# A change to a kernel

A Trainium2 kernel in raw Bass for eight cores. Each change is traced through the code before it is run; then its result is given, and at the end why.

## The inputs

From the reference program:

~~~python
kernel_name = 'mk_prb_d1_jaxref_2048_7b3ef3'
def setup_inputs(seed: int = 0):
    np.random.seed(seed)
    _w = jnp.asarray
    def _L0_attn_setup():
        import jax, jax.numpy as jnp
        import numpy as np
        import math
        HIDDEN = 2048
        HEADS = 16
        HEAD_DIM = HIDDEN // HEADS
        MAX_SEQ = 2048
        BATCH = 2
        SEQ = 2048
        def _rope_tables(seq_len, dim):
            inv_freq = 1.0 / 10000.0 ** (np.arange(0, dim, 2, dtype=np.float32) / dim)
            t = np.arange(seq_len, dtype=np.float32)
            freqs = np.einsum('i,j->ij', t, inv_freq)
            emb = np.concatenate([freqs, freqs], axis=-1)
            return (jnp.asarray(np.cos(emb)), jnp.asarray(np.sin(emb)))
        def _rotate_half(t):
            t1, t2 = (t[..., :t.shape[-1] // 2], t[..., t.shape[-1] // 2:])
            return jnp.concatenate([-t2, t1], axis=-1)
        key = jax.random.key(seed)
        ks = jax.random.split(key, 5)
        s = 1.0 / math.sqrt(HIDDEN)
        x = jax.random.normal(ks[0], (BATCH, SEQ, HIDDEN), dtype=jnp.float32)
        Wq = jax.random.normal(ks[1], (HIDDEN, HIDDEN), dtype=jnp.float32) * s
        Wk = jax.random.normal(ks[2], (HIDDEN, HIDDEN), dtype=jnp.float32) * s
        Wv = jax.random.normal(ks[3], (HIDDEN, HIDDEN), dtype=jnp.float32) * s
        Wo = jax.random.normal(ks[4], (HIDDEN, HIDDEN), dtype=jnp.float32) * s
        return {'x': x, 'Wq': Wq, 'Wk': Wk, 'Wv': Wv, 'Wo': Wo}
    _L0_attn_in = _L0_attn_setup()
    def _L0_ffn_setup():
        import jax, jax.numpy as jnp
        import numpy as np
        B, L, D = (2, 1024, 2048)
        E, K = (8, 2)
        H, HS = (1408, 2816)
        key = jax.random.key(seed)
        ks = jax.random.split(key, 9)
        s = 0.02
        return {'x': jax.random.normal(ks[0], (B, L, D), dtype=jnp.float32), 'gate_w': jax.random.normal(ks[1], (E, D), dtype=jnp.float32) * s, 'w_gate': jax.random.normal(ks[2], (E, D, H), dtype=jnp.float32) * s, 'w_up': jax.random.normal(ks[3], (E, D, H), dtype=jnp.float32) * s, 'w_down': jax.random.normal(ks[4], (E, H, D), dtype=jnp.float32) * s, 'shgate_w': jax.random.normal(ks[5], (D,), dtype=jnp.float32) * s, 'shw_gate': jax.random.normal(ks[6], (D, HS), dtype=jnp.float32) * s, 'shw_up': jax.random.normal(ks[7], (D, HS), dtype=jnp.float32) * s, 'shw_down': jax.random.normal(ks[8], (HS, D), dtype=jnp.float32) * s}
    _L0_ffn_in = _L0_ffn_setup()
    _d = {
        "L0_attn_x": _L0_attn_in["x"],
        "L0_attn_Wq": _L0_attn_in["Wq"],
        "L0_attn_Wk": _L0_attn_in["Wk"],
        "L0_attn_Wv": _L0_attn_in["Wv"],
        "L0_attn_Wo": _L0_attn_in["Wo"],
        "L0_ffn_gate_w": _L0_ffn_in["gate_w"],
        "L0_ffn_w_gate": _L0_ffn_in["w_gate"],
        "L0_ffn_w_up": _L0_ffn_in["w_up"],
        "L0_ffn_w_down": _L0_ffn_in["w_down"],
        "L0_ffn_shgate_w": _L0_ffn_in["shgate_w"],
        "L0_ffn_shw_gate": _L0_ffn_in["shw_gate"],
        "L0_ffn_shw_up": _L0_ffn_in["shw_up"],
        "L0_ffn_shw_down": _L0_ffn_in["shw_down"],
    }
    _x0 = _d["L0_attn_x"]
    _d["L0_attn_x"] = jax.random.normal(jax.random.fold_in(jax.random.key(seed), 1), (8, 2048, 2048), dtype=_x0.dtype)
    del _x0
    return _d
~~~

## The kernel

This version passes the check below. Parts that the changes do not touch are left out, as marked.

~~~python
import math
from contextlib import ExitStack
import numpy as np
import concourse.bass as bass
import concourse.mybir as mybir
from concourse.bass_utils import run_bass_kernel_spmd
F32 = mybir.dt.float32
BF16 = mybir.dt.bfloat16
I32 = mybir.dt.int32
AF = mybir.ActivationFunctionType
ALU = mybir.AluOpType
AX = mybir.AxisListType
S = 2048
D = 2048
DC = 16
TC = 16
NH = 16
QB = 1024
NST = 24
HM = 1408
HMC = 11
HS = 2816
HSC = 22
WROW = DC * HM
BLOCKS = []
# ... lines 26 to 30 left out
NBLK = len(BLOCKS)
NSLOT = 4992
NCHUNK = NSLOT // 128
HCOL = ((0, 512), (512, 1024), (1024, HM))
def ngrp(b):
    return HMC if BLOCKS[b][2] > 1 else 3
B_SHIFT = 24.0
SCALE = 1.0 / math.sqrt(128.0)
LN_EPS = 1e-5
PIH = math.pi / 2.0
def chunk(s):
    q0, cc = (0, s) if s < 8 else (QB, s - 8)
    return q0, cc, max(0, cc * 128 - q0)
def pieces(d0):
    return [(d0, 512), (512, QB)] if d0 < 512 else [(d0, QB)]
def moves(h, s):
    out = []
    if h % 4 == 0 and h < 12:
        for a, j in ((0, 4), (2, 5), (12, 6), (14, 7)):
            if a <= s < a + 2:
                out += [("v", h + j, (s - a) * 2), ("v", h + j, (s - a) * 2 + 1)]
    if h + 2 < NH:
        if 8 <= s < 12:
            out.append(("k", h + 2, s - 8))
        if 16 <= s < 20:
            out.append(("q", h + 2, s - 16))
    return out
def sums(h, s):
    if s in (1, 2) and h > 0:
        return (h - 1, 1, s - 1)
    if s in (9, 10) and h < NH:
        return (h, 0, s - 9)
    return None
def half(h, s):
    if s < 16:
        return (("kq"[s // 8], h + 1, s % 8 // 2), s % 2) if h + 1 < NH else None
    return (("v", h // 4 + 1, (h % 4) * 4 + (s - 16) // 2), s % 2) if h < 12 else None
def turned(h, s):
    if s % 2 and 3 <= s < 19 and h + 1 < NH:
        return ("kq"[(s - 3) // 8], h + 1, (s - 3) % 8 // 2)
    return None
FIRST = (("k", 0), ("q", 0), ("v", 0), ("v", 1), ("v", 2), ("v", 3))
# ... lines 73 to 94 left out
        self.tp = {}
# ... lines 96 to 110 left out
        self.mm = {}
# ... lines 112 to 173 left out
def build_program():
    n = Count()
    tp = n.tp
    nc = bass.Bass("TRN2", target_bir_lowering=False)
    x_d = nc.dram_tensor("x", [S, D], F32, kind="ExternalInput").ap()
    wq_d = nc.dram_tensor("L0_attn_Wq", [D, D], F32, kind="ExternalInput").ap()
    wk_d = nc.dram_tensor("L0_attn_Wk", [D, D], F32, kind="ExternalInput").ap()
    wv_d = nc.dram_tensor("L0_attn_Wv", [D, D], F32, kind="ExternalInput").ap()
    wo_d = nc.dram_tensor("L0_attn_Wo", [D, D], F32, kind="ExternalInput").ap()
    gw_d = nc.dram_tensor("L0_ffn_gate_w", [8, D], F32, kind="ExternalInput").ap()
    wg_d = nc.dram_tensor("L0_ffn_w_gate", [8, D, HM], F32, kind="ExternalInput").ap()
    wu_d = nc.dram_tensor("L0_ffn_w_up", [8, D, HM], F32, kind="ExternalInput").ap()
    wd_d = nc.dram_tensor("L0_ffn_w_down", [8, HM, D], F32, kind="ExternalInput").ap()
    sgw_d = nc.dram_tensor("L0_ffn_shgate_w", [D], F32, kind="ExternalInput").ap()
    swg_d = nc.dram_tensor("L0_ffn_shw_gate", [D, HS], F32, kind="ExternalInput").ap()
    swu_d = nc.dram_tensor("L0_ffn_shw_up", [D, HS], F32, kind="ExternalInput").ap()
    swd_d = nc.dram_tensor("L0_ffn_shw_down", [HS, D], F32, kind="ExternalInput").ap()
    out_d = nc.dram_tensor("out", [S, D], F32, kind="ExternalOutput").ap()
    xn_d = nc.dram_tensor("xn_s", [S, D], BF16, kind="Internal").ap()
    apre_d = nc.dram_tensor("apre_s", [NH, 128, S], BF16, kind="Internal").ap()
    sh_d = nc.dram_tensor("sh_s", [S, D], BF16, kind="Internal").ap()
    tok_d = nc.dram_tensor("tok_s", [NSLOT, 1], I32, kind="Internal").ap()
    y_d = nc.dram_tensor("y_s", [NSLOT, D], BF16, kind="Internal").ap()
    gb_d = nc.dram_tensor("gate_s", [8 * 128, WROW], BF16, kind="Internal").ap()
    ub_d = nc.dram_tensor("up_s", [8 * 128, WROW], BF16, kind="Internal").ap()
    db_d = nc.dram_tensor("down_s", [8 * 128, WROW], BF16, kind="Internal").ap()
    st = ExitStack()
    def sb(name, shape, dtype):
        return st.enter_context(nc.sbuf_tensor(name, shape, dtype))
    def sem(name):
        return st.enter_context(nc.semaphore(name))
    BIG = sb("BIG", [128, 98304], BF16)
    cosT = sb("cosT", [128, 2048], BF16)
    sinS = sb("sinS", [128, 2048], BF16)
# ... lines 208 to 211 left out
    gstage = sb("gstage", [128, 2048], BF16)
# ... lines 213 to 225 left out
    PS_S = st.enter_context(nc.psum_tensor("PS_S", [128, QB], F32))
    PS_V = st.enter_context(nc.psum_tensor("PS_V", [128, QB], F32))
    PF = [st.enter_context(nc.psum_tensor("PF%d" % i, [128, 512], F32)) for i in range(4)]
    PB = [PF[2][:, :], PF[3][:, :], PS_S[:, 0:512], PS_S[:, 512:1024], PS_V[:, 0:512], PS_V[:, 512:1024]]
    PM = [PS_S[:, 0:512], PS_S[:, 512:1024], PS_V[:, 0:512], PS_V[:, 512:1024], PF[0][:, :], PF[1][:, :]]
    def half16(bank):
        return bank.bitcast(BF16)[:, 0:512]
# ... lines 233 to 235 left out
    def ar(a, b):
        return BIG[:, A0 + a:A0 + b]
    def xnt(dc, t0, t1):
        return BIG[:, dc * 2048 + t0: dc * 2048 + t1]
    xnt_3d = BIG[:, 0:32768].rearrange("p (c q) -> p c q", c=16, q=2048)
    WT = {"k": ar(0, 2048), "q": ar(2048, 4096)}
    WvT = ar(4096, 12288)
    WvT_3d = WvT.rearrange("p (c u) -> p c u", c=16, u=512)
    V = [ar(12288, 20480), ar(20480, 28672)]
# ... lines 245 to 265 left out
    def stage(w, j):
        if w != "v":
            return w, j + 1 if j == 0 else j + 2
        if j < 2:
            return j, 1
        if j < 4:
            return "kq"[j - 2], 2
        return j % 2, j // 2
    RT = ar(60416, 63488).bitcast(F32)
    ROFF = {}
# ... lines 276 to 283 left out
    def rv(name):
        o, w = ROFF[name]
        return RT[:, o:o + w]
    def rv3(name):
        return rv(name).rearrange("p (t e) -> p t e", e=8)
# ... lines 289 to 309 left out
    def sh(hc, c0, c1):
        return ar(shoff[hc] + c0, shoff[hc] + c1)
    def sdw(q, hc):
        if q % 2 == 0:
            return sdslot[0][0][:, hc * 512:(hc + 1) * 512]
        if hc < 20:
            return sdslot[1][0][:, hc * 512:(hc + 1) * 512]
        return sdslot[1][1][:, (hc - 20) * 512:(hc - 19) * 512]
    RG = BIG[:, 0:22528]
    RU = ar(20480, 43008)
    RD = ar(43008, 65536)
    xb = BIG[:, 22528:30720]
    xb_3d = xb.rearrange("p (c q) -> p c q", c=16, q=512)
    hT = ar(0, 5632)
    hT_3d = hT.rearrange("p (c q) -> p c q", c=HMC, q=512)
    hrow = ar(9728, 11136)
    yst = [ar(5632, 7680), ar(7680, 9728)]
    xg = [ar(12288 + k * 2048, 14336 + k * 2048) for k in range(4)] + [BIG[:, 30720:32768], cosT[:, :], sinS[:, :],
                                                                       gstage[:, :]]
    won = [BIG[:, k * 2048:(k + 1) * 2048] for k in range(11)] + [ar(12288 + k * 2048, 14336 + k * 2048) for k in range(4)]
    won.append(BIG[:, 22528:24576])
    woT_3d = ar(20480, 53248).rearrange("p (c o) -> p c o", c=16, o=2048)
    apg = [BIG[:, 24576:32768]] + [BIG[:, k * 8192:(k + 1) * 8192] for k in range(3)]
    xsum = [ar(o, o + 4096).bitcast(F32) for o in (0, 4096, 8192, 53248)]
    shl = [ar(12288, 14336), ar(14336, 16384)]
    yg1 = [ar(57344, 59392), ar(59392, 61440)]
    yg2 = [ar(61440, 63488), ar(63488, 65536)]
    const_pool = sem("const_pool")
    const_dve = sem("const_dve")
    const_act = sem("const_act")
    tab = sem("tab")
# ... lines 341 to 366 left out
    ap_st = [sem("ap_st0"), sem("ap_st1")]
# ... lines 368 to 374 left out
    mm = sem("mm")
    bk_ev = [sem("bk_ev%d" % i) for i in range(6)]
    tp_done = sem("tp_done")
    tp_ev = [sem("tp_evD"), sem("tp_evA")]
    sg_ld = [sem("sg_ld0"), sem("sg_ld1")]
    su_ld = [sem("su_ld0"), sem("su_ld1")]
    sd_ld = [sem("sd_ld0"), sem("sd_ld1")]
    sh_st = [sem("sh_st%d" % i) for i in range(8)]
    xg_ld = [sem("xg_ld%d" % i) for i in range(8)]
    rg_ld, ru_ld, rd_ld = sem("rg_ld"), sem("ru_ld"), sem("rd_ld")
    y_st = [sem("y_st0"), sem("y_st1")]
    wo_ld = sem("wo_ld")
    apg_ld = [sem("apg_ld%d" % i) for i in range(4)]
    xs_ld = [sem("xs_ld%d" % i) for i in range(4)]
    sh_ld = [sem("sh_ld0"), sem("sh_ld1")]
    yg_ld = [sem("yg_ld0"), sem("yg_ld1")]
    comb = sem("comb")
    out_st = [sem("out_st%d" % i) for i in range(4)]
    LAST_WO = tp["wo", TC - 1, 3]
    NTAB = 2 + 6 * 11
    RT_MASK, RT_END = 14, 91
    def masks(t):
        return sum(1 for u in range(t % NST + 1) if chunk(u)[1] * 128 >= chunk(u)[0]) + t // NST * 16
    def adds(t):
        return t + 1 + t // NST * 2 + (t % NST >= 7) + (t % NST == 23)
    def nsum(h, qb, i):
        return h * 4 + qb * 2 + i
    def pg_read(eng, key):
        i = n.pg[key]
        eng.wait_ge(pg_ev[i % 6], i // 6 + 1)
    def sg_read(eng, key):
        i = n.sg[key]
        eng.wait_ge(sg_ev[i % 2], i // 2 + 1)
    def hg_read(eng, key):
        i = n.hg[key]
        eng.wait_ge(hg_ev[i % 2], i // 2 + 1)
    def slice_moved(eng, w, j):
        for g in range(4):
            (pg_read if (w, j, g) in n.pg else sg_read)(eng, (w, j, g))
    def slice_read(eng, w, j):
        if (w, j, 3) in n.pg:
            eng.wait_ge(pg_mm, n.pg[w, j, 3] + 1)
        else:
            eng.wait_ge(sg_mm, n.sg[w, j, 3] + 1)
    def slice_place(w, j, g):
        if w == "v":
            return WvT_3d[:, g * 4:(g + 1) * 4, j % 4 * 128:(j % 4 + 1) * 128]
        return WT[w][:, g * 512:(g + 1) * 512]
    def quad(src):
        return src.rearrange("p (c u) -> p c u", c=4, u=128)
    def evicted(eng, g):
        if g % 2:
            eng.wait_ge(tp_ev[1], g // 2 + 1)
            eng.wait_ge(tp_ev[0], g // 2 + 1)
        else:
            eng.wait_ge(tp_ev[0], g // 2 + 1)
            if g:
                eng.wait_ge(tp_ev[1], g // 2)
    def bank(i):
        return PM[i % 6]
    def bank_free(eng, i):
        if i >= 6:
            eng.wait_ge(bk_ev[i % 6], i // 6)
    def bank_read(eng, i):
        eng.wait_ge(bk_ev[i % 6], i // 6 + 1)
    def banks_read(eng, i):
        for j in range(max(0, i - 5), i + 1):
            bank_read(eng, j)
    def moved(b, j):
        if b + 1 == NBLK:
            return []
        t = [tp["x", b + 1, c, g] for c in range(BLOCKS[b + 1][2]) for g in range(4)]
        m = BLOCKS[b][2] * 4
        if m == 4:
            return t if j < 0 else []
        return t[j * len(t) // m:(j + 1) * len(t) // m]
    x_of = {tp["x", b, c, g]: (b, c, g) for b in range(NBLK) for c in range(BLOCKS[b][2]) for g in range(4)}
    def prog_gpsimd(g):
        g.iota(io_j[:], pattern=[[1, 128]], base=0, channel_multiplier=0).then_inc(const_pool, 1)
        g.iota(io_i[:], pattern=[[0, 128]], base=0, channel_multiplier=1).then_inc(const_pool, 1)
        g.dma_start(out=gstage[0:8, :], in_=gw_d).then_inc(gate_ld[0], 16)
        g.dma_start(out=gstage[8:9, :], in_=sgw_d.rearrange("(o d) -> o d", o=1)).then_inc(gate_ld[1], 16)
        def load_w(w, j):
            sl = stage(w, j)[0]
            g.dma_start(out=stg[sl], in_=wsrc[w][j * 128:(j + 1) * 128, :]).then_inc(w_ld[sl], 16)
# ... lines 460 to 469 left out
        L = 1
        while L < S - 1:
            w = min(L, S - 1 - L)
            g.wait_ge(tab, nt)
            g.tensor_scalar(out=rsc[0][0:64, 0:w], in0=cosF[0:64, 1:1 + w], scalar1=cosF[0:64, L:L + 1],
                            scalar2=None, op0=ALU.mult).then_inc(tab, 1)
            g.tensor_scalar(out=rsc[1][0:64, 0:w], in0=sinF[0:64, 1:1 + w], scalar1=sinF[0:64, L:L + 1],
                            scalar2=None, op0=ALU.mult).then_inc(tab, 1)
            g.wait_ge(tab, nt + 2)
            g.tensor_tensor(out=cosF[0:64, L + 1:L + 1 + w], in0=rsc[0][0:64, 0:w],
# ... lines 480 to 523 left out
        def casts_done(i):
            for j in (i - 1, i):
                g.wait_ge(cast[j % 2], 16 * (j // 2 + 1))
# ... lines 527 to 531 left out
        for h in range(NH):
# ... lines 533 to 547 left out
            if h == 14:
# ... lines 549 to 552 left out
                for tc in range(TC):
                    for sl in (slot1, slot2):
                        g.indirect_dma_start(
                            out=tok_d, out_offset=bass.IndirectOffsetOnAxis(ap=sl[:, tc:tc + 1], axis=0),
                            in_=tokid[:, tc:tc + 1], in_offset=None).then_inc(tok_s, 16)
                g.wait_ge(tok_s, 16 * 2 * TC)
                with nc.allow_non_contiguous_dma(reason="one table of 23 KB"):
# ... lines 560 to 565 left out
        def load_sd(q):
            src = swd_d[:, q * 512:(q + 1) * 512].rearrange("(c p) d -> p c d", p=128)
            if q == 0:
                for i in range(2):
                    g.wait_ge(ap_st[i], 16 * NH // 2)
            if q == 1:
                g.wait_ge(mm, n.mm["su", HSC - 1, 3] + 1)
# ... lines 573 to 575 left out
            if q % 2 == 0:
                g.dma_start(out=sdslot[0][0].rearrange("p (c d) -> p c d", d=512), in_=src).then_inc(sd_ld[0], 16)
            else:
                g.dma_start(out=sdslot[1][0].rearrange("p (c d) -> p c d", d=512), in_=src[:, 0:20, :]
# ... lines 580 to 600 left out
        def gather_x(b):
            for c in range(BLOCKS[b][2]):
                k = n.ch[b, c]
                if k >= 8:
                    pb, pc = [p for p in n.ch if n.ch[p] == k - 8][0]
                    g.wait_ge(tp_done, tp["x", pb, pc, 3] + 1)
                t = BLOCKS[b][1] // 128 + c
                g.indirect_dma_start(out=xg[k % 8], out_offset=None, in_=xn_d,
                                     in_offset=bass.IndirectOffsetOnAxis(ap=tix[:, t:t + 1], axis=0)).then_inc(xg_ld[k % 8], 16)
        def load_expert(b, table, dst, s):
            k = BLOCKS[b][0]
            g.indirect_dma_start(out=dst, out_offset=None, in_=table,
                                 in_offset=bass.IndirectOffsetOnAxis(ap=wix[:, k:k + 1], axis=0)).then_inc(s, 16)
# ... lines 614 to 635 left out
        for b in range(1, NBLK):
# ... lines 637 to 640 left out
            g.wait_ge(mm, n.mm["u", b - 1, ngrp(b - 1) - 1] + 1)
            load_expert(b, ub_d, RU, ru_ld)
            g.wait_ge(mm, n.mm["d", b - 1, BLOCKS[b - 1][2] * 4 - 1] + 1)
            load_expert(b, db_d, RD, rd_ld)
        g.wait_ge(mm, n.mm["g", NBLK - 1, HMC - 1] + 1)
        for k in range(TC):
            if k == 15:
                g.wait_ge(mm, n.mm["u", NBLK - 1, HMC - 1] + 1)
            g.dma_start(out=won[k], in_=wo_d[k * 128:(k + 1) * 128, :]).then_inc(wo_ld, 16)
        g.wait_ge(mm, n.mm["d", NBLK - 1, 15] + 1)
        for i in range(2):
            g.wait_ge(y_st[i], 16 * ((NCHUNK + 1 - i) // 2))
        for tc in range(TC):
            if tc >= 2:
                g.wait_ge(comb, 3 * (tc - 2) + 2)
# ... lines 656 to 658 left out
    def prog_sync(s):
# ... lines 660 to 667 left out
        for h in range(NH):
            s.wait_ge(nrm_done, 4 * (h + 1))
            s.dma_start(out=apre_d[h], in_=apre[h % 2]).then_inc(ap_st[h % 2], 16)
        for k in range(4 * TC):
            q, tc = divmod(k, TC)
            bank_read(s, n.mm["sd", q, tc])
            s.dma_start(out=sh_d[tc * 128:(tc + 1) * 128, q * 512:(q + 1) * 512], in_=shst[k % 8]
                        ).then_inc(sh_st[k % 8], 16)
        for b in range(NBLK):
            for c in range(BLOCKS[b][2]):
                k = n.ch[b, c]
                for q in range(4):
                    bank_read(s, n.mm["d", b, c * 4 + q])
                r = BLOCKS[b][1] + c * 128
                s.dma_start(out=y_d[r:r + 128, :], in_=yst[k % 2]).then_inc(y_st[k % 2], 16)
        def load_ap(i):
            s.dma_start(out=apg[i].rearrange("p (c t) -> p c t", c=16),
                        in_=apre_d[:, :, i * 512:(i + 1) * 512].rearrange("c p t -> p c t")).then_inc(apg_ld[i], 16)
        def load_xs(tc):
            s.dma_start(out=xsum[tc % 4], in_=x_d[tc * 128:(tc + 1) * 128, :]).then_inc(xs_ld[tc % 4], 16)
        def load_sh(tc):
            s.dma_start(out=shl[tc % 2], in_=sh_d[tc * 128:(tc + 1) * 128, :]).then_inc(sh_ld[tc % 2], 16)
        for i in range(2):
            s.wait_ge(ap_st[i], 16 * NH // 2)
        s.wait_ge(mm, n.mm["u", NBLK - 1, HMC - 1] + 1)
        load_ap(0)
        for i in range(8):
            s.wait_ge(sh_st[i], 16 * TC // 2)
        s.wait_ge(mm, n.mm["d", NBLK - 1, 15] + 1)
        for tc in range(4):
            load_xs(tc)
        s.wait_ge(tp_done, LAST_WO + 1)
        for tc in range(2):
            load_sh(tc)
        for i in range(1, 4):
            load_ap(i)
        for tc in range(TC):
            for q in range(4):
                bank_read(s, n.mm["o", tc, q])
            s.dma_start(out=out_d[tc * 128:(tc + 1) * 128, :], in_=xsum[tc % 4]).then_inc(out_st[tc % 4], 16)
            if 1 <= tc and tc + 3 < TC:
                s.wait_ge(out_st[(tc - 1) % 4], 16 * ((tc - 1) // 4 + 1))
                load_xs(tc + 3)
# ... lines 711 to 715 left out
    def prog_tensor(t):
        def pg_bank(key):
            i = n.pg[key]
            if i >= 6:
                t.wait_ge(pg_ev[i % 6], i // 6)
            return PB[i % 6]
        def pg_slice(w, j):
            sl, k = stage(w, j)
            t.wait_ge(w_ld[sl], 16 * k)
            for g in range(4):
                b = half16(pg_bank((w, j, g)))
                for i in range(4):
                    m = t.transpose(b[:, i * 128:(i + 1) * 128], stg[sl][:, (g * 4 + i) * 128:(g * 4 + i + 1) * 128],
                                    ident[:])
                m.then_inc(pg_mm, 1)
        def pg_rows(tc):
            t.wait_ge(xn_done, tc + 1)
            for g in range(4):
                b = half16(pg_bank(("ln", tc, g)))
                for i in range(4):
                    m = t.transpose(b[:, i * 128:(i + 1) * 128],
                                    xnsc[tc % 2][:, (g * 4 + i) * 128:(g * 4 + i + 1) * 128], ident[:])
                m.then_inc(pg_mm, 1)
        def pg_rot(w, h, p):
            hg_read(t, (w, h, p))
            t.matmul(pg_bank(("rot", w, h, p)), rotM[:], (raw if w == "k" else rawq)[:, p * 512:(p + 1) * 512],
                     start=True, stop=True).then_inc(pg_mm, 1)
        def product(key, h2=None):
            w, j, p = key
            i = n.hg[key]
# ... lines 746 to 756 left out
        def first_kq(p):
            for tc in range(4 * p, 4 * p + 4):
                for g in range(4):
                    pg_read(t, ("ln", tc, g))
            product(("k", 0, p))
            product(("q", 0, p))
        def first_v(tc):
            for g in range(4):
                pg_read(t, ("ln", tc, g))
            product(("v", 0, tc))
# ... lines 767 to 800 left out
        def sg_bank(key):
            i = n.sg[key]
            if i >= 2:
                t.wait_ge(sg_ev[i % 2], i // 2)
            return PF[2 + i % 2][:, :]
        def scores(k):
            h, s = divmod(k, NST)
            q0, cc, d0 = chunk(s)
            if s == 0:
                t.wait_ge(rope_done, 8 * (h + 1))
            if k:
                t.wait_ge(ex_done, k)
            for a, b in pieces(d0):
                m = t.matmul(PS_S[:, a:b], kT[h % 2][:, cc * 128:(cc + 1) * 128], qT[h % 2][:, q0 + a:q0 + b],
                             start=True, stop=True)
            m.then_inc(sc_done, 1)
# ... lines 817 to 833 left out
        def sum_up(h, qb, i):
            t.wait_ge(add_done, adds(h * NST + (23 if qb else 7)))
            t.matmul(sg_bank(("sum", h, qb, i)), ones_sq[:], accb[:, i * 512:(i + 1) * 512], start=True, stop=True
                     ).then_inc(sg_mm, 1)
# ... lines 838 to 883 left out
        for i in range(2):
            sum_up(NH - 1, 1, i)
        def group6(i, ops):
            bank_free(t, i)
            last = len(ops) - 1
            for k, (w, x) in enumerate(ops):
                m = t.matmul(bank(i)[:, 0:x.shape[1]], w, x, start=(k == 0), stop=(k == last))
            m.then_inc(mm, 1)
        t.wait_ge(ap_done, 2 * NH)
        for i in range(2):
            t.wait_ge(hg_ev[i], len(n.hg) // 2)
# ... lines 895 to 902 left out
        for q in range(4):
            t.wait_ge(sd_ld[q % 2], 16 * (1 + q % 2) * (q // 2 + 1))
            for tc in range(TC):
                group6(n.mm["sd", q, tc], [(sh(hc, tc * 128, (tc + 1) * 128), sdw(q, hc)) for hc in range(HSC)])
        def group(idx, src):
            if idx >= 2:
                t.wait_ge(tp_ev[idx % 2], idx // 2)
            b = half16(PF[2 + idx % 2][:, :])
            for j in range(4):
                m = t.transpose(b[:, j * 128:(j + 1) * 128], src(j), ident[:])
            m.then_inc(tp_done, 1)
        def rows(i):
            b, c, g4 = x_of[i]
            k = n.ch[b, c]
            t.wait_ge(xg_ld[k % 8], 16 * (k // 8 + 1))
            group(i, lambda j: xg[k % 8][:, (g4 * 4 + j) * 128:(g4 * 4 + j + 1) * 128])
# ... lines 919 to 921 left out
        for b in range(NBLK):
# ... lines 923 to 936 left out
            if nch == 1:
                for i in moved(b, -1):
                    rows(i)
                for g in range(3):
                    bank_read(t, n.mm["u", b, g])
                    i = tp["h", b, g]
                    t.wait_ge(tp_ev[i % 2], i // 2)
                    d = half16(PF[2 + i % 2][:, :])
                    for c in range(4 if g < 2 else 3):
                        m = t.transpose(d[:, c * 128:(c + 1) * 128], hrow[:, g * 512 + c * 128:g * 512 + (c + 1) * 128],
                                        ident[:])
                    m.then_inc(tp_done, 1)
                evicted(t, tp["h", b, 2])
            else:
                banks_read(t, n.mm["u", b, HMC - 1])
            for j in range(nch * 4):
                c, q = divmod(j, 4)
                group6(n.mm["d", b, j], [(hT[:, hc * 512 + c * 128:hc * 512 + (c + 1) * 128],
                                          RD[:, hc * D + q * 512:hc * D + (q + 1) * 512]) for hc in range(HMC)])
                for i in moved(b, j):
                    rows(i)
        for k in range(TC):
            t.wait_ge(wo_ld, 16 * TC)
            for g4 in range(4):
                group(tp["wo", k, g4], lambda j: won[k][:, (g4 * 4 + j) * 128:(g4 * 4 + j + 1) * 128])
        evicted(t, LAST_WO)
        for tc in range(TC):
            t.wait_ge(apg_ld[tc // 4], 16)
            for q in range(4):
                a0 = (tc % 4) * 128
                group6(n.mm["o", tc, q], [(apg[tc // 4][:, ic * 512 + a0:ic * 512 + a0 + 128],
                                           woT_3d[:, ic, q * 512:(q + 1) * 512]) for ic in range(DC)])
    def prog_vector(v):
        for i, val in enumerate((-B_SHIFT, LN_EPS, PIH, 0.0)):
            v.memset(cpool[:, i:i + 1], float(val)).then_inc(const_dve, 1)
        v.wait_ge(const_pool, 2)
        v.tensor_tensor(out=ident[:], in0=io_j[:], in1=io_i[:], op=ALU.is_equal).then_inc(const_dve, 1)
        v.tensor_tensor(out=mask128[:], in0=io_j[:], in1=io_i[:], op=ALU.is_ge).then_inc(const_dve, 1)
        v.tensor_tensor(out=tri[:], in0=io_j[:], in1=io_i[:], op=ALU.is_gt).then_inc(const_dve, 1)
        v.tensor_scalar(out=csc[:, 0:128], in0=io_j[:], scalar1=64.0, scalar2=None, op0=ALU.add).then_inc(const_dve, 1)
        v.tensor_scalar(out=csc[:, 128:256], in0=io_j[:], scalar1=-64.0, scalar2=None, op0=ALU.add).then_inc(const_dve, 1)
        v.wait_ge(const_dve, 9)
        v.tensor_tensor(out=csc[:, 256:384], in0=io_i[:], in1=csc[:, 0:128], op=ALU.is_equal).then_inc(const_dve, 1)
# ... lines 980 to 982 left out
        def stats(tc):
            c = tc % 2 * 24
            v.wait_ge(x_ld[tc % 4], 16 * (tc // 4 + 1))
            for b in range(4):
                v.bn_stats(out=lnst[:, c + b * 6:c + (b + 1) * 6], in_=xtile[tc % 4][:, b * 512:(b + 1) * 512]
                           ).then_inc(bn_done, 1)
            v.wait_ge(bn_done, 5 * tc + 4)
            v.bn_aggr(out=lnst[:, 48 + 2 * tc:50 + 2 * tc], in_=lnst[:, c:c + 24]).then_inc(bn_done, 1)
        def nmr(tc):
            v.wait_ge(rstd_done, 2 * tc + 2)
            v.scalar_tensor_tensor(out=lnst[:, 98 + tc:99 + tc], in0=lnst[:, 48 + 2 * tc:49 + 2 * tc], scalar=-1.0,
                                   in1=lnst[:, 82 + tc:83 + tc], op0=ALU.mult, op1=ALU.mult).then_inc(nmr_done, 1)
        def pg_evict(key, dst, src):
            i = n.pg[key]
            v.wait_ge(pg_mm, i + 1)
            v.tensor_copy(out=dst, in_=src).then_inc(pg_ev[i % 6], 1)
        def pg_bank(key):
            return PB[n.pg[key] % 6]
        def pg_slice(w, j):
            for g in (0, 2):
                b = half16(pg_bank((w, j, g)))
                pg_evict((w, j, g), slice_place(w, j, g), quad(b) if w == "v" else b)
        def rope(w, h, p, src, mm_, ev, key, number):
            u = h * 8 + (w == "q") * 4 + p
            if h == 0:
# ... lines 1008 to 1015 left out
            v.wait_ge(mm_, number + 1)
            v.tensor_tensor(out=o, in0=src, in1=sinS[:, c], op=ALU.mult).then_inc(ev, 1)
            v.wait_ge(ev, key)
            v.wait_ge(t1_done, u + 1)
            v.tensor_tensor(out=o, in0=o, in1=t1b[:, c], op=ALU.add).then_inc(rope_done, 1)
        def pg_rot(w, p):
            if w == "k" and p == 0:
                v.wait_ge(rope_ld, 64)
            i = n.pg["rot", w, 0, p]
            rope(w, 0, p, PB[i % 6], pg_mm, pg_ev[i % 6], i // 6 + 1, i)
        def first(tc):
            for g in (0, 2):
                pg_evict(("ln", tc, g), xnt_3d[:, g * 4:(g + 1) * 4, tc * 128:(tc + 1) * 128],
                         quad(half16(pg_bank(("ln", tc, g)))))
            if tc < 6:
                pg_slice(*FIRST[tc])
            if tc in (8, 11, 14):
                pg_rot("k", (tc - 8) // 3)
                pg_rot("q", (tc - 8) // 3)
# ... lines 1035 to 1050 left out
        def rstep(instr):
            nonlocal rd
            rd += 1
            instr.then_inc(rt_dve, 1)
            v.wait_ge(rt_dve, rd)
        def t3(ap):
            return ap.rearrange("p (t e) -> p t e", e=8)
        def over_e(ap):
            return ap.unsqueeze(2).broadcast_to([128, ap.shape[1], 8])
        def over_t(ap, k):
            return ap.unsqueeze(1).broadcast_to([128, k, 8])
        def top(lg, m, mask):
            rstep(v.tensor_reduce(out=m, in_=lg, axis=AX.X, op=ALU.max))
            rstep(v.tensor_tensor(out=r_a, in0=lg, in1=over_e(m), op=ALU.is_ge))
            rstep(v.tensor_tensor(out=r_a, in0=r_a, in1=over_t(rev, TC), op=ALU.mult))
            rstep(v.tensor_reduce(out=r_s, in_=r_a, axis=AX.X, op=ALU.max))
            rstep(v.tensor_tensor(out=mask, in0=r_a, in1=over_e(r_s), op=ALU.is_equal))
# ... lines 1068 to 1095 left out
        def upto_e(src, dst):
            rstep(v.tensor_tensor(out=e8, in0=over_t(src, 8), in1=upto, op=ALU.mult))
            rstep(v.tensor_reduce(out=dst, in_=e8, axis=AX.X, op=ALU.add))
# ... lines 1099 to 1151 left out
        def slots_e():
            rstep(v.tensor_copy(out=pcol, in_=io_i[:, 0:1]))
            for c, o, m in ((c5, 0, 4), (c2, 4, 8), (c1, 12, 8)):
                rstep(v.tensor_tensor(out=e8[:, 0:m, :], in0=over_t(c, m), in1=over_e(io8[:, 0:m]), op=ALU.is_le))
                rstep(v.tensor_reduce(out=tmp8[:, 0:m], in_=e8[:, 0:m, :], axis=AX.X, op=ALU.add))
                rstep(v.tensor_scalar(out=tmp8[:, 0:m], in0=tmp8[:, 0:m], scalar1=7.0, scalar2=128.0, op0=ALU.min,
                                      op1=ALU.mult))
                rstep(v.tensor_scalar(out=wix[:, o:o + m], in0=tmp8[:, 0:m], scalar1=pcol, scalar2=None, op0=ALU.add))
            assert rd == RT_END, rd
        def normed(h, qb, i):
            j = nsum(h, qb, i)
            c = qb * QB + i * 512
            v.wait_ge(ap_done, 2 * h + qb + 1)
            v.wait_ge(rep_done, j + 1)
            v.tensor_tensor(out=apre[h % 2][:, c:c + 512], in0=apre[h % 2][:, c:c + 512], in1=rep[i], op=ALU.mult
                            ).then_inc(nrm_done, 1)
# ... lines 1168 to 1219 left out
        for hc in range(HSC):
            for p in range(4):
                k = hc * 4 + p
                if k == 0:
                    for j in range(2):
                        v.wait_ge(ap_st[j], 16 * NH // 2)
                i = n.mm["su", hc, p]
                bank_read(v, n.mm["sg", hc, p])
# ... lines 1228 to 1230 left out
        for q in range(4):
            for tc in range(TC):
                k = q * TC + tc
                i = n.mm["sd", q, tc]
                if k % 2:
# ... lines 1236 to 1239 left out
                    v.tensor_scalar(out=shst[k % 8], in0=bank(i), scalar1=sgate[:, tc:tc + 1], scalar2=None,
                                    op0=ALU.mult).then_inc(bk_ev[i % 6], 1)
        def evict(idx, dst, src):
            v.wait_ge(tp_done, idx + 1)
            v.tensor_copy(out=dst, in_=src).then_inc(tp_ev[0], 1)
        def rows(i):
            b, c, g4 = x_of[i]
            if i % 2 == 0:
                evict(i, xb_3d[:, g4 * 4:(g4 + 1) * 4, c * 128:(c + 1) * 128],
                      quad(half16(PF[2][:, :])))
        for c in range(BLOCKS[0][2]):
            for g4 in range(4):
                rows(tp["x", 0, c, g4])
        for b in range(NBLK):
            nch = BLOCKS[b][2]
            w = nch * 128
            for k in range(ngrp(b)):
# ... lines 1257 to 1270 left out
            for j in range(nch * 4):
                c, q = divmod(j, 4)
                if j % 2:
                    i = n.mm["d", b, j]
                    k = n.ch[b, c]
                    if k >= 2:
                        v.wait_ge(y_st[k % 2], 16 * (k // 2))
                    v.wait_ge(mm, i + 1)
                    v.tensor_copy(out=yst[k % 2][:, q * 512:(q + 1) * 512], in_=bank(i)).then_inc(bk_ev[i % 6], 1)
                for i in moved(b, j):
                    rows(i)
        for i in range(2):
            v.wait_ge(y_st[i], 16 * ((NCHUNK + 1 - i) // 2))
        for k in range(TC):
            for g4 in range(4):
                i = tp["wo", k, g4]
                if i % 2 == 0:
                    evict(i, woT_3d[:, g4 * 4:(g4 + 1) * 4, k * 128:(k + 1) * 128],
                          quad(half16(PF[2][:, :])))
        for tc in range(TC):
            xt = xsum[tc % 4]
            v.wait_ge(xs_ld[tc % 4], 16 * (tc // 4 + 1))
            v.wait_ge(yg_ld[tc % 2], 32 * (tc // 2 + 1))
            v.scalar_tensor_tensor(out=xt, in0=yg1[tc % 2], scalar=w1[:, tc:tc + 1], in1=xt,
                                   op0=ALU.mult, op1=ALU.add).then_inc(comb, 1)
# ... lines 1296 to 1299 left out
            v.wait_ge(sh_ld[tc % 2], 16 * (tc // 2 + 1))
            v.tensor_tensor(out=xt, in0=xt, in1=shl[tc % 2], op=ALU.add).then_inc(comb, 1)
            v.wait_ge(comb, 3 * tc + 3)
            for q in range(4):
# ... lines 1304 to 1307 left out
    def prog_scalar(s):
# ... lines 1309 to 1315 left out
        def rstd(tc):
            s.wait_ge(bn_done, 5 * tc + 5)
            s.activation(out=lnst[:, 80 + tc % 2:81 + tc % 2], in_=lnst[:, 49 + 2 * tc:50 + 2 * tc], func=AF.Ln,
                         bias=LN_EPS).then_inc(rstd_done, 1)
            s.wait_ge(rstd_done, 2 * tc + 1)
            s.activation(out=lnst[:, 82 + tc:83 + tc], in_=lnst[:, 80 + tc % 2:81 + tc % 2], func=AF.Exp, scale=-0.5
                         ).then_inc(rstd_done, 1)
        def normalize(tc):
            s.wait_ge(nmr_done, tc + 1)
            if tc >= 2:
                s.wait_ge(pg_mm, n.pg["ln", tc - 2, 3] + 1)
                s.wait_ge(xn_st[tc % 2], 16 * (tc // 2))
            s.activation(out=xnsc[tc % 2], in_=xtile[tc % 4], func=AF.Identity, scale=lnst[:, 82 + tc:83 + tc],
                         bias=lnst[:, 98 + tc:99 + tc]).then_inc(xn_done, 1)
        def pg_evict(key, dst, src):
            i = n.pg[key]
            s.wait_ge(pg_mm, i + 1)
            s.copy(out=dst, in_=src).then_inc(pg_ev[i % 6], 1)
        def pg_slice(w, j):
            for g in (1, 3):
                b = half16(PB[n.pg[w, j, g] % 6])
                pg_evict((w, j, g), slice_place(w, j, g), quad(b) if w == "v" else b)
        def hg_evict(key, dst, w=512):
            i = n.hg[key]
            s.wait_ge(hg_mm, i + 1)
            s.activation(out=dst, in_=PF[i % 2][:, 0:w], func=AF.Identity).then_inc(hg_ev[i % 2], 1)
        def raw_piece(w, h, p):
            if h == 0:
# ... lines 1344 to 1357 left out
        def v_tile(G, tc):
            if G == 0 and tc == 8:
                s.wait_ge(xn_done, TC)
            hg_evict(("v", G, tc), V[G % 2][:, tc * 512:(tc + 1) * 512])
        def first(tc):
            for g in (1, 3):
                pg_evict(("ln", tc, g), xnt_3d[:, g * 4:(g + 1) * 4, tc * 128:(tc + 1) * 128],
                         quad(half16(PB[n.pg["ln", tc, g] % 6])))
            if tc < 6:
                pg_slice(*FIRST[tc])
            if tc >= 6:
                v_tile(0, tc - 6)
            if tc in (7, 10, 13):
                raw_piece("k", 0, (tc - 7) // 3)
                raw_piece("q", 0, (tc - 7) // 3)
# ... lines 1373 to 1388 left out
        def exps(k):
            h, st_ = divmod(k, NST)
            d0 = chunk(st_)[2]
            if k >= 3:
                s.wait_ge(pv_done, k - 2)
                s.wait_ge(add_done, adds(k - 3))
            s.wait_ge(sc_done, k + 1)
            s.activation(out=probs[k % 3][:, d0:QB], in_=PS_S[:, d0:QB], func=AF.Exp, scale=SCALE, bias=-B_SHIFT
                         ).then_inc(ex_done, 1)
        def block_out(h, qb):
            s.wait_ge(pv_done, h * NST + (24 if qb else 8))
            if h >= 2 and qb == 0:
                s.wait_ge(ap_st[h % 2], 16 * (h // 2))
            s.activation(out=apre[h % 2][:, qb * QB:(qb + 1) * QB], in_=PS_V[:, :], func=AF.Identity
                         ).then_inc(ap_done, 1)
        def log_sum(h, qb, i):
            j = n.sg["sum", h, qb, i]
            s.wait_ge(sg_mm, j + 1)
            s.activation(out=lnt[i], in_=PF[2 + j % 2][:, :], func=AF.Ln).then_inc(sg_ev[j % 2], 1)
        def reciprocal(h, qb, i):
            k = nsum(h, qb, i)
            sg_read(s, ("sum", h, qb, i))
            if k >= 4:
                s.wait_ge(nrm_done, k - 1)
            elif k >= 2:
                s.wait_ge(nrm_done, k - 1)
            s.activation(out=rep[i], in_=lnt[i], func=AF.Exp, scale=-1.0).then_inc(rep_done, 1)
# ... lines 1416 to 1418 left out
        for k in range(NH * NST):
# ... lines 1420 to 1426 left out
            for w, j, g in moves(h, st_):
                if w != "v" or g % 2:
                    i = n.sg[w, j, g]
                    b = half16(PF[2 + i % 2][:, :])
                    s.wait_ge(sg_mm, i + 1)
                    s.copy(out=slice_place(w, j, g), in_=quad(b) if w == "v" else b).then_inc(sg_ev[i % 2], 1)
            if k and half(*divmod(k - 1, NST)):
                (w, j, p), i = half(*divmod(k - 1, NST))
# ... lines 1435 to 1453 left out
        for hc in range(HSC):
            for p in range(4):
# ... lines 1456 to 1460 left out
                s.activation(out=sgsil[k % 2], in_=bank(i), func=AF.Silu).then_inc(bk_ev[i % 6], 1)
        s.wait_ge(rope_done, 8 * NH)
        s.wait_ge(rt_act, 3)
        for q in range(4):
            for tc in range(TC):
                k = q * TC + tc
                if k % 2 == 0:
# ... lines 1468 to 1471 left out
                    s.activation(out=shst[k % 8], in_=bank(i), func=AF.Identity, scale=sgate[:, tc:tc + 1]
                                 ).then_inc(bk_ev[i % 6], 1)
        def evict(idx, dst, src):
            s.wait_ge(tp_done, idx + 1)
            s.copy(out=dst, in_=src).then_inc(tp_ev[1], 1)
        def rows(i):
            b, c, g4 = x_of[i]
            if i % 2:
                evict(i, xb_3d[:, g4 * 4:(g4 + 1) * 4, c * 128:(c + 1) * 128],
                      quad(half16(PF[3][:, :])))
        for c in range(BLOCKS[0][2]):
            for g4 in range(4):
                rows(tp["x", 0, c, g4])
        for b in range(NBLK):
            nch = BLOCKS[b][2]
            w = nch * 128
            for k in range(ngrp(b)):
# ... lines 1489 to 1501 left out
            for j in range(nch * 4):
                c, q = divmod(j, 4)
                if j % 2 == 0:
                    i = n.mm["d", b, j]
                    k = n.ch[b, c]
                    if k >= 2:
                        s.wait_ge(y_st[k % 2], 16 * (k // 2))
                    s.wait_ge(mm, i + 1)
                    s.activation(out=yst[k % 2][:, q * 512:(q + 1) * 512], in_=bank(i), func=AF.Identity
                                 ).then_inc(bk_ev[i % 6], 1)
                for i in moved(b, j):
                    rows(i)
        for i in range(2):
            s.wait_ge(y_st[i], 16 * ((NCHUNK + 1 - i) // 2))
        for k in range(TC):
            for g4 in range(4):
                i = tp["wo", k, g4]
                if i % 2:
                    evict(i, woT_3d[:, g4 * 4:(g4 + 1) * 4, k * 128:(k + 1) * 128],
                          quad(half16(PF[3][:, :])))
    block = st.enter_context(nc.Block())
    with st:
        block.sync(prog_sync)
        block.tensor(prog_tensor)
        block.vector(prog_vector)
        block.scalar(prog_scalar)
        block.gpsimd(prog_gpsimd)
    return nc
_CACHE = {}
def _get_program():
    if "nc" not in _CACHE:
        _CACHE["nc"] = build_program()
    return _CACHE["nc"]
def kernel(L0_attn_x, L0_attn_Wq, L0_attn_Wk, L0_attn_Wv, L0_attn_Wo,
# ... lines 1536 to 1538 left out
    B = x.shape[0]
# ... lines 1540 to 1559 left out
~~~

## The check

Each version is built for the chip and then run in the instruction-level simulator with its race detector on. The run must end, and the outputs must be finite and agree with the reference within bounds. A version can fail by a data race, a semaphore race, a deadlock, NaN or inf, wrong values, a read of memory that it has not written, or a refusal by the build. The simulator fills memory that was never written with NaN and refuses most reads of bytes that still belong to an earlier tile.

## Change 1, to the kernel above

~~~diff
--- before.py
+++ after.py
@@ -326,12 +326,20 @@
     yst = [ar(5632, 7680), ar(7680, 9728)]
     xg = [ar(12288 + k * 2048, 14336 + k * 2048) for k in range(4)] + [BIG[:, 30720:32768], cosT[:, :], sinS[:, :],
                                                                        gstage[:, :]]
-    won = [BIG[:, k * 2048:(k + 1) * 2048] for k in range(11)] + [ar(12288 + k * 2048, 14336 + k * 2048) for k in range(4)]
-    won.append(BIG[:, 22528:24576])
-    woT_3d = ar(20480, 53248).rearrange("p (c o) -> p c o", c=16, o=2048)
-    apg = [BIG[:, 24576:32768]] + [BIG[:, k * 8192:(k + 1) * 8192] for k in range(3)]
+    won = ([BIG[:, k * 2048:(k + 1) * 2048] for k in range(11)]
+           + [ar(12288 + k * 2048, 14336 + k * 2048) for k in range(4)] + [gstage[:, :]])
     xsum = [ar(o, o + 4096).bitcast(F32) for o in (0, 4096, 8192, 53248)]
-    shl = [ar(12288, 14336), ar(14336, 16384)]
+    shl = [ar(49152, 51200), ar(51200, 53248)]
+    def woT(c, n):
+        a = ar(20480 + c * 2048, 20480 + (c + n) * 2048) if c < 11 else BIG[:, c * 2048:(c + n) * 2048]
+        return a.rearrange("p (c o) -> p c o", o=2048)
+    apg = [None, ar(43008, 47104), BIG[:, 0:8192], BIG[:, 8192:16384], ar(12288, 20480)]
+    def ap_tile(tc, ic):
+        if tc < 2:
+            return (cosT if ic < 8 else sinS)[:, ic % 8 * 256 + tc * 128:ic % 8 * 256 + (tc + 1) * 128]
+        if tc < 4:
+            return apg[1][:, ic * 256 + (tc - 2) * 128:ic * 256 + (tc - 1) * 128]
+        return apg[tc // 4 + 1][:, ic * 512 + tc % 4 * 128:ic * 512 + (tc % 4 + 1) * 128]
     yg1 = [ar(57344, 59392), ar(59392, 61440)]
     yg2 = [ar(61440, 63488), ar(63488, 65536)]
     const_pool = sem("const_pool")
@@ -383,8 +391,8 @@
     xg_ld = [sem("xg_ld%d" % i) for i in range(8)]
     rg_ld, ru_ld, rd_ld = sem("rg_ld"), sem("ru_ld"), sem("rd_ld")
     y_st = [sem("y_st0"), sem("y_st1")]
-    wo_ld = sem("wo_ld")
-    apg_ld = [sem("apg_ld%d" % i) for i in range(4)]
+    wo_ld = [sem("wo_ld%d" % i) for i in range(TC)]
+    apg_ld = [sem("apg_ld%d" % i) for i in range(5)]
     xs_ld = [sem("xs_ld%d" % i) for i in range(4)]
     sh_ld = [sem("sh_ld0"), sem("sh_ld1")]
     yg_ld = [sem("yg_ld0"), sem("yg_ld1")]
@@ -644,9 +652,7 @@
             load_expert(b, db_d, RD, rd_ld)
         g.wait_ge(mm, n.mm["g", NBLK - 1, HMC - 1] + 1)
         for k in range(TC):
-            if k == 15:
-                g.wait_ge(mm, n.mm["u", NBLK - 1, HMC - 1] + 1)
-            g.dma_start(out=won[k], in_=wo_d[k * 128:(k + 1) * 128, :]).then_inc(wo_ld, 16)
+            g.dma_start(out=won[k], in_=wo_d[k * 128:(k + 1) * 128, :]).then_inc(wo_ld[k], 16)
         g.wait_ge(mm, n.mm["d", NBLK - 1, 15] + 1)
         for i in range(2):
             g.wait_ge(y_st[i], 16 * ((NCHUNK + 1 - i) // 2))
@@ -674,6 +680,14 @@
             s.dma_start(out=sh_d[tc * 128:(tc + 1) * 128, q * 512:(q + 1) * 512], in_=shst[k % 8]
                         ).then_inc(sh_st[k % 8], 16)
         for b in range(NBLK):
+            if b == NBLK - 1:
+                for i in range(2):
+                    s.wait_ge(ap_st[i], 16 * NH // 2)
+                s.wait_ge(mm, n.mm["u", NBLK - 1, HMC - 1] + 1)
+                for i, buf in enumerate((cosT, sinS)):
+                    s.dma_start(out=buf[:, :].rearrange("p (c t) -> p c t", c=8),
+                                in_=apre_d[i * 8:(i + 1) * 8, :, 0:256].rearrange("c p t -> p c t")
+                                ).then_inc(apg_ld[0], 16)
             for c in range(BLOCKS[b][2]):
                 k = n.ch[b, c]
                 for q in range(4):
@@ -681,26 +695,28 @@
                 r = BLOCKS[b][1] + c * 128
                 s.dma_start(out=y_d[r:r + 128, :], in_=yst[k % 2]).then_inc(y_st[k % 2], 16)
         def load_ap(i):
+            a, b = (256, 512) if i == 1 else ((i - 1) * 512, i * 512)
             s.dma_start(out=apg[i].rearrange("p (c t) -> p c t", c=16),
-                        in_=apre_d[:, :, i * 512:(i + 1) * 512].rearrange("c p t -> p c t")).then_inc(apg_ld[i], 16)
+                        in_=apre_d[:, :, a:b].rearrange("c p t -> p c t")).then_inc(apg_ld[i], 16)
         def load_xs(tc):
             s.dma_start(out=xsum[tc % 4], in_=x_d[tc * 128:(tc + 1) * 128, :]).then_inc(xs_ld[tc % 4], 16)
         def load_sh(tc):
             s.dma_start(out=shl[tc % 2], in_=sh_d[tc * 128:(tc + 1) * 128, :]).then_inc(sh_ld[tc % 2], 16)
-        for i in range(2):
-            s.wait_ge(ap_st[i], 16 * NH // 2)
-        s.wait_ge(mm, n.mm["u", NBLK - 1, HMC - 1] + 1)
-        load_ap(0)
         for i in range(8):
             s.wait_ge(sh_st[i], 16 * TC // 2)
         s.wait_ge(mm, n.mm["d", NBLK - 1, 15] + 1)
-        for tc in range(4):
-            load_xs(tc)
+        load_xs(0)
+        load_sh(0)
+        load_ap(1)
+        for i in range(2):
+            s.wait_ge(y_st[i], 16 * ((NCHUNK + 1 - i) // 2))
+        load_xs(1)
+        load_sh(1)
         s.wait_ge(tp_done, LAST_WO + 1)
-        for tc in range(2):
-            load_sh(tc)
-        for i in range(1, 4):
+        for i in range(2, 5):
             load_ap(i)
+            if i < 4:
+                load_xs(i)
         for tc in range(TC):
             for q in range(4):
                 bank_read(s, n.mm["o", tc, q])
@@ -955,17 +971,19 @@
                                           RD[:, hc * D + q * 512:hc * D + (q + 1) * 512]) for hc in range(HMC)])
                 for i in moved(b, j):
                     rows(i)
-        for k in range(TC):
-            t.wait_ge(wo_ld, 16 * TC)
-            for g4 in range(4):
-                group(tp["wo", k, g4], lambda j: won[k][:, (g4 * 4 + j) * 128:(g4 * 4 + j + 1) * 128])
+                if b == NBLK - 1:
+                    t.wait_ge(wo_ld[j], 16)
+                    for g4 in range(4):
+                        group(tp["wo", j, g4], lambda i: won[j][:, (g4 * 4 + i) * 128:(g4 * 4 + i + 1) * 128])
         evicted(t, LAST_WO)
         for tc in range(TC):
-            t.wait_ge(apg_ld[tc // 4], 16)
+            if tc < 4:
+                t.wait_ge(apg_ld[tc // 2], 32 if tc < 2 else 16)
+            else:
+                t.wait_ge(apg_ld[tc // 4 + 1], 16)
             for q in range(4):
-                a0 = (tc % 4) * 128
-                group6(n.mm["o", tc, q], [(apg[tc // 4][:, ic * 512 + a0:ic * 512 + a0 + 128],
-                                           woT_3d[:, ic, q * 512:(q + 1) * 512]) for ic in range(DC)])
+                group6(n.mm["o", tc, q], [(ap_tile(tc, ic), woT(ic, 1)[:, 0, q * 512:(q + 1) * 512])
+                                          for ic in range(DC)])
     def prog_vector(v):
         for i, val in enumerate((-B_SHIFT, LN_EPS, PIH, 0.0)):
             v.memset(cpool[:, i:i + 1], float(val)).then_inc(const_dve, 1)
@@ -1279,14 +1297,13 @@
                     v.tensor_copy(out=yst[k % 2][:, q * 512:(q + 1) * 512], in_=bank(i)).then_inc(bk_ev[i % 6], 1)
                 for i in moved(b, j):
                     rows(i)
-        for i in range(2):
-            v.wait_ge(y_st[i], 16 * ((NCHUNK + 1 - i) // 2))
-        for k in range(TC):
-            for g4 in range(4):
-                i = tp["wo", k, g4]
-                if i % 2 == 0:
-                    evict(i, woT_3d[:, g4 * 4:(g4 + 1) * 4, k * 128:(k + 1) * 128],
-                          quad(half16(PF[2][:, :])))
+                if b == NBLK - 1:
+                    evict(tp["wo", j, 0], woT(0, 4)[:, :, j * 128:(j + 1) * 128], quad(half16(PF[2][:, :])))
+                    i = tp["wo", j, 2]
+                    v.wait_ge(tp_done, i + 1)
+                    src = quad(half16(PF[2][:, :]))
+                    v.tensor_copy(out=woT(8, 3)[:, :, j * 128:(j + 1) * 128], in_=src[:, 0:3, :])
+                    v.tensor_copy(out=woT(11, 1)[:, :, j * 128:(j + 1) * 128], in_=src[:, 3:4, :]).then_inc(tp_ev[0], 1)
         for tc in range(TC):
             xt = xsum[tc % 4]
             v.wait_ge(xs_ld[tc % 4], 16 * (tc // 4 + 1))
@@ -1511,14 +1528,10 @@
                                  ).then_inc(bk_ev[i % 6], 1)
                 for i in moved(b, j):
                     rows(i)
-        for i in range(2):
-            s.wait_ge(y_st[i], 16 * ((NCHUNK + 1 - i) // 2))
-        for k in range(TC):
-            for g4 in range(4):
-                i = tp["wo", k, g4]
-                if i % 2:
-                    evict(i, woT_3d[:, g4 * 4:(g4 + 1) * 4, k * 128:(k + 1) * 128],
-                          quad(half16(PF[3][:, :])))
+                if b == NBLK - 1:
+                    for g4 in (1, 3):
+                        evict(tp["wo", j, g4], woT(g4 * 4, 4)[:, :, j * 128:(j + 1) * 128],
+                              quad(half16(PF[3][:, :])))
     block = st.enter_context(nc.Block())
     with st:
         block.sync(prog_sync)
~~~

### Trace

1. The diff in order.
 - `won[15]` moves from `BIG[:, 22528:24576]` to `gstage`. `woT_3d` becomes `woT(c, n)`, split between an `ar` part and a `BIG` part. `shl` moves to `ar(49152, 53248)`. `apg` gets five entries, and `ap_tile` reads `cosT`/`sinS` for tc 0 and 1.
 - `wo_ld` becomes 16 semaphores and `apg_ld` five.
 - gpsimd drops the wait before `won[15]`.
 - sync loads `cosT`/`sinS` before the last block's y stores, then reorders `load_xs`, `load_sh` and `load_ap`.
 - tensor transposes Wo inside the last block's `j` loop, four groups per `j`, through `PF[2]` and `PF[3]`.
 - vector takes `tp["wo", j, 0]` and `tp["wo", j, 2]` from `PF[2]`. Scalar takes g4 1 and 3 from `PF[3]`. Both lose the `i % 2` test and the `y_st` waits.

2. Regions. `xnt_3d` ends at 32768 and `BIG` has 98304 columns, so `ar(0, 65536)` starts at 32768 if A0 is that value (its line is left out). `woT` for c 0 to 10 is `ar(20480, 43008)`, exactly `RU`. For c 11 to 15 it is `BIG[22528:32768]`, which is `xb` plus `xg[4]`. The call `woT(8, 3)` ends at `ar(43008)`, `woT(11, 1)` is `BIG[22528:24576]`, and `woT(12, 4)` ends at 32768. No call straddles the split.

3. Are `RU` and `xb` still being read when Wo is evicted? The u groups of the last block precede its d groups on TensorE, and the Trainium skill's TensorE page states that matmuls start and complete in program order. The evictions wait on `tp_done` for transposes issued after d group j, so u is over. `xg[4]` was transposed during the previous block's `moved`. This is closed by `v.wait_ge(tp_done, idx + 1)` and its scalar twin.

4. The `won` buffers. `won[0..10]` is `RG`, and gpsimd waits for `n.mm["g", NBLK - 1, HMC - 1] + 1`. `won[11..14]` and `gstage` are gather slots whose transposes precede that g on the same queue. The dropped u wait protected `xb`, which `won` no longer uses. Each load has its own semaphore, and tensor waits `wo_ld[j]` for 16.

5. `cosT`/`sinS`. 8 heads × 256 = 2048 columns, which fits. Both DMAs add 16 to `apg_ld[0]` and the reader waits for 32, the full total of both. They follow `ap_st` and the last u. As gather slots 5 and 6 they were transposed earlier.

6. Later loads. `xsum[0]` = `ar(0, 4096)` lies in `hT`, and `shl[0]` and `apg[1]` lie in `RD`; all follow the last d. `xsum[1]` = `ar(4096, 8192)` overlaps `yst[0]`, and `xsum[2]` overlaps `yst[1]`; both come after the `y_st` waits. `apg[2]`, `apg[3]` and `apg[4]` cover `won` and wait for `LAST_WO`. These are in order.

7. Which bank does a Wo transpose use? `group(idx, ...)` takes `PF[2 + idx % 2]`, by the parity of the index. The removed vector code tested `i % 2 == 0`; the new code assumes `tp["wo", j, 0]` is even. Is it? The Count lines are left out, but the numbers must be contiguous, because `tp_done` rises by one per group and waits use `idx + 1`.
 The groups before Wo are four per chunk (`x_of`) and three per one-chunk block (`for g in range(3)`). No printed line pads the three to four.

8. Count them. The chunks total NCHUNK = 4992 / 128 = 39; the waits `16 * ((NCHUNK + 1 - i) // 2)` need 20 and 19 y stores, which agrees. The x groups are 39 × 4 = 156, even. The parity therefore follows the number of one-chunk blocks.
 BLOCKS is left out. `slots_e` gives three kinds: `(c5, 0, 4), (c2, 4, 8), (c1, 12, 8)`, which read as 512, 256 and 128 rows, so 4, 2 and 1 chunks. With at most 4, 8 and 8 of each, 4a + 2b + c = 39 has only a = 4, b = 8, c = 7. In any case c is odd, because 39 is odd and the other sizes are even.
 The h groups are then 7 × 3 = 21, and the first Wo index is 156 + 21 = 177, odd. Only three-chunk blocks could change the parity, and no printed line points to them.

9. Run j = 0 with base 177.
 - Index 177 (g4 = 0) waits `tp_ev[1]` >= 88. The earlier odd indices 1 to 175 number 88, so it passes. It writes `PF[3]`, and `tp_done` becomes 178.
 - Vector's `evict(177)` waits `tp_done` >= 178 and reads `PF[2]`, which still holds the group of index 176.
 - Tensor goes on to index 178, bank `PF[2]`, waiting `tp_ev[0]` >= 89. The earlier even indices 0 to 176 number 89, all evicted, so the wait is already met.
 So TensorE writes `PF[2]` while VectorE reads `PF[2]`, and no semaphore orders the two: the read needs only 178, the write only old evictions. The Trainium skill's PSUM page calls a TensorE write and a VectorE read in one bank and quadrant at once a collision.

10. Does scalar suffer the same? `evict(178)` reads `PF[3]`, which holds index 177. Index 179 writes `PF[3]` after `tp_ev[1]` >= 89, which is scalar's own increment after that read. That pair is ordered, but the data belongs to g4 = 0 and lands in the place of g4 = 1. Every vector read is likewise one group off, so `woT` would be wrong as well.

11. Does it hang? `LAST_WO` = 177 + 63 = 240, even, so `evicted` wants `tp_ev[0]` >= 121 and `tp_ev[1]` >= 120. Vector reaches 89 + 32 = 121 and scalar 88 + 32 = 120. No deadlock.

12. Vector's added first `tensor_copy` has no increment; the following copy carries `tp_ev[0]`. VectorE's queue is strict FIFO, and the skill's VectorE page has the next op start only after the pipe empties, so the second copy's increment covers the first. Both read one PSUM input, two-byte elements, into SBUF, which is legal.

13. Weighing. The buffer moves close. The lost parity test does not: with an odd number of one-chunk blocks, vector reads the bank that tensor is then free to fill. The unordered access to `PF[2]` at index 178 is met first and exists on every schedule; wrong Wo columns would follow. The remaining doubt is the unprinted BLOCKS and Count. The forecast is a data race on that PSUM bank.

Verdict before the run: it fails with a data race (chance of passing: 20 in 100).

### Result

The version failed with a data race.

~~~text
PsumBankConflict: PSUM bank conflict (core 0): DVE READ(PF2) and the earlier PE WRITE(PF2) both use PSUM bank 6, partitions 0-31, and nothing orders them: the earlier instruction is PE instruction #17222 and engine DVE is only synchronized with PE instructions through #17218.
Prior Instruction I-21425 :  PE Matmult out=[dt.bfloat16@PF2_set+384:[[1024, 128], [1, 128]]] in=[dt.bfloat16@ident_set:[[128, 128], [1, 128]], dt.bfloat16@BIG_set+896:[[98304, 128], [1, 128]]] start_tensor_calc=True stop_tensor_calc=True is_transpose=True tile_size=(128, 128) tile_position=(0, 0)  update:S[tp_done]++1
Current Instruction I-27745 : DVE TensorCopy out=[dt.bfloat16@BIG_set+53248:[[98304, 128], [2048, 4], [1, 128]]] in=[dt.bfloat16@PF2_set:[[1024, 128], [1, 512]]]  update:S[tp_evD]++1
  F
~~~

## Trying a fix

Steps 7 to 9 found this. Source `BIG_set+896` is `won[0]`, g4 = 1, written to PF2 by PE #17222; DVE, synchronized through #17218, evicts g4 = 0 to `BIG_set+53248`. Both engines must choose groups by index parity again, and either must split g4 = 2.

~~~diff
--- before.py
+++ after.py
@@ -1299,10 +1299,15 @@
                     rows(i)
                 if b == NBLK - 1:
-                    evict(tp["wo", j, 0], woT(0, 4)[:, :, j * 128:(j + 1) * 128], quad(half16(PF[2][:, :])))
-                    i = tp["wo", j, 2]
-                    v.wait_ge(tp_done, i + 1)
                     src = quad(half16(PF[2][:, :]))
-                    v.tensor_copy(out=woT(8, 3)[:, :, j * 128:(j + 1) * 128], in_=src[:, 0:3, :])
-                    v.tensor_copy(out=woT(11, 1)[:, :, j * 128:(j + 1) * 128], in_=src[:, 3:4, :]).then_inc(tp_ev[0], 1)
+                    for g4 in range(4):
+                        i = tp["wo", j, g4]
+                        if i % 2:
+                            continue
+                        if g4 == 2:
+                            v.wait_ge(tp_done, i + 1)
+                            v.tensor_copy(out=woT(8, 3)[:, :, j * 128:(j + 1) * 128], in_=src[:, 0:3, :])
+                            evict(i, woT(11, 1)[:, :, j * 128:(j + 1) * 128], src[:, 3:4, :])
+                        else:
+                            evict(i, woT(g4 * 4, 4)[:, :, j * 128:(j + 1) * 128], src)
         for tc in range(TC):
             xt = xsum[tc % 4]
@@ -1530,7 +1535,15 @@
                     rows(i)
                 if b == NBLK - 1:
-                    for g4 in (1, 3):
-                        evict(tp["wo", j, g4], woT(g4 * 4, 4)[:, :, j * 128:(j + 1) * 128],
-                              quad(half16(PF[3][:, :])))
+                    src = quad(half16(PF[3][:, :]))
+                    for g4 in range(4):
+                        i = tp["wo", j, g4]
+                        if i % 2 == 0:
+                            continue
+                        if g4 == 2:
+                            s.wait_ge(tp_done, i + 1)
+                            s.copy(out=woT(8, 3)[:, :, j * 128:(j + 1) * 128], in_=src[:, 0:3, :])
+                            evict(i, woT(11, 1)[:, :, j * 128:(j + 1) * 128], src[:, 3:4, :])
+                        else:
+                            evict(i, woT(g4 * 4, 4)[:, :, j * 128:(j + 1) * 128], src)
     block = st.enter_context(nc.Block())
     with st:
~~~

Each reader now takes the bank that `group` wrote, and the next write to that bank waits for that reader's count. Two indices per j still go to each engine, so the totals stay 121 and 120. The split moves to ScalarE when g4 = 2 is odd; its first copy has no increment and rests on in-order completion. The moved loads never ran past this fault and may hide another, but their regions and waits agree, so a pass is likely. Chance of passing: 82 in 100.

The patched version passed the check.

The pass bears out the parity repair. The patch cures the fault: each engine reads the bank `group` filled, waits for that group and counts it; no overlap or part of the change is given up. The parity test is not the only cure: fixed positions chosen for the odd first index, with the split on ScalarE, would match the banks too. With an odd first index vector's `g4 == 2` branch is never built, so it is unproven. The forecast's 121 and 120 rest on the left-out numbering. The patched version was not run on a chip.

## Why change 1 failed

The bank and the eviction semaphore of a transpose group follow its running index: `group` writes `PF[2 + idx % 2]` and waits on `tp_ev[idx % 2]`. That rule comes from the code; the bank rule comes from the message and the PSUM page. Before the change, `if i % 2 == 0:` in vector and `if i % 2:` in scalar kept each reader on the bank of its own group, whatever the first Wo index was.

A chip would be harmed: the PSUM page says a TensorE write and a VectorE read in one bank and quadrant at the same time raise `PSUM_COLLISION`, and that colliding reads mostly get wrong data. Reads without a collision would still take the wrong group (not run).

The trace in hindsight. The verdict's forecast was right. Step 7 raised the parity question, step 8 answered it and step 9 drew the race from it; the unordered pair there is the reported one.

Step 12 is false in "the next op start only after the pipe empties": the VectorE page adds that "A next op that is not held starts earlier", and denies that DRAIN is a data-visibility fence. The patched version keeps such a pair with one increment. With an odd first index, g4 = 2 is odd, so scalar runs it, and it passed the check there.

Steps 8, 9 and 11 rest on the left-out BLOCKS and Count. The result settles that the first index is odd, not that it is 177. Recounted from 177, the values 88, 89, 121 and 120 hold. Step 2's A0 is settled: 53248 - 20480 = 32768. The mixed-up groups of step 10 are gone from the patched version, which pairs bank and index again.

To carry over. When a rewrite replaces an index-parity test by fixed positions, count whether the running index starts even, because the bank and the eviction semaphore are still chosen from that index.
